# A change to a kernel

A Trainium2 kernel in Tile. Each change is traced through the code before it is run; then its result is given, and at the end why.

## The inputs

From the reference program:

~~~python
kernel_name = 'mk_macaron_d2_jaxref_r8_e0b0c8'
~~~

The reference program's inputs, by name, type and shape:

~~~text
L0_attn_x: float32 [4, 512, 128]
L0_attn_wq: float32 [128, 128]
L0_attn_wk: float32 [128, 128]
L0_attn_wv: float32 [128, 128]
L0_attn_out_w: float32 [128, 128]
L0_attn_out_b: float32 [128]
L0_ffn_q_node_w: float32 [15, 128]
L0_ffn_q_node_b: float32 [15]
L0_ffn_q_w1: float32 [16, 128, 64]
L0_ffn_q_b1: float32 [16, 64]
L0_ffn_q_w2: float32 [16, 64, 128]
L0_ffn_q_b2: float32 [16, 128]
L0_ffn_k_node_w: float32 [15, 128]
L0_ffn_k_node_b: float32 [15]
L0_ffn_k_w1: float32 [16, 128, 64]
L0_ffn_k_b1: float32 [16, 64]
L0_ffn_k_w2: float32 [16, 64, 128]
L0_ffn_k_b2: float32 [16, 128]
L0_ffn_v_node_w: float32 [15, 128]
L0_ffn_v_node_b: float32 [15]
L0_ffn_v_w1: float32 [16, 128, 64]
L0_ffn_v_b1: float32 [16, 64]
L0_ffn_v_w2: float32 [16, 64, 128]
L0_ffn_v_b2: float32 [16, 128]
L1_attn_norm_w: float32 [128]
L1_attn_W_in: float32 [128, 512]
L1_attn_conv_w: float32 [256, 4]
L1_attn_conv_b: float32 [256]
L1_attn_W_x: float32 [256, 96]
L1_attn_W_dt: float32 [64, 256]
L1_attn_b_dt: float32 [256]
L1_attn_A_log: float32 [256, 16]
L1_attn_D: float32 [256]
L1_attn_W_out: float32 [256, 128]
L1_ffn_gate_w: float32 [8, 128]
L1_ffn_gate_bias: float32 [8]
L1_ffn_w1: float32 [8, 256, 128]
L1_ffn_w2: float32 [8, 128, 256]
L1_ffn_w3: float32 [8, 256, 128]
L1_ffn_sw1: float32 [256, 128]
L1_ffn_sw2: float32 [128, 256]
L1_ffn_sw3: float32 [256, 128]
~~~

## The kernel

This version passes the check below. Parts that the changes do not touch are left out, as marked.

~~~python
from contextlib import ExitStack
from functools import partial
from itertools import cycle
import ml_dtypes
import numpy as np
import concourse.bacc as bacc
import concourse.bass as bass
import concourse.tile as tile
from concourse import mybir
from concourse._compat import with_exitstack
from concourse.bass import ts
from concourse.bass_utils import run_bass_kernel_spmd
F32 = mybir.dt.float32
# ... lines 14 to 20 left out
P = 128
B, S, D = 4, 512, 128
NT = S // P
# ... lines 24 to 31 left out
TIMES = dict(
# ... lines 33 to 50 left out
    consts=(361.2, 362.2),
    s0=(374.7, 417.7, 419.7, 505.7),
    s1=(474.9, 519.2, 521.2, 607.2),
    s2=(562.0, 605.0, 607.0, 692.9),
    s3=(653.8, 696.7, 698.7, 785.6),
    f0=(609.5, 623.7, 634.6, 687.6),
    f1=(685.4, 699.6, 705.3, 758.3),
    f2=(709.0, 723.2, 729.8, 797.5),
    f3=(766.3, 780.5, 787.5, 846.6),
)
HEAD_LAG = 0.39
HEADS, HD = 16, 8
# ... lines 63 to 76 stand in the diff
BUFS = {
# ... lines 78 to 91 stand in the diff
    const = ctx.enter_context(tc.tile_pool(name="const", bufs=1))
    wp = ctx.enter_context(tc.tile_pool(name="work", bufs=1))
    psum = ctx.enter_context(tc.tile_pool(name="psum", bufs=None, space=bass.MemoryType.PSUM))
    def bank(role):
        return psum.tile([P, S], F32, tag=role, name=role, bufs=BANKS[role])
    scratch = const.tile([P, SCRATCH], F32, tag="scratch", name="scratch")
    turns, taken_of = {}, [0]
    def tiny(shape, tag, bufs=2):
        n = int(np.prod(shape[1:]))
        if tag not in turns:
            first = taken_of[0]
            taken_of[0] += bufs * n
            assert taken_of[0] <= SCRATCH
            turns[tag] = cycle([scratch[:, first + n * i : first + n * i + n] for i in range(bufs)])
        out = next(turns[tag])
        if len(shape) == 2:
            return out
        names = "abcd"[: len(shape) - 1]
        sizes = dict(zip(names, shape[1:]))
        return out.rearrange(f"p ({' '.join(names)}) -> p {' '.join(names)}", **sizes)
    def work(role, shape=(S,), dtype=F32):
        return wp.tile([P, *shape], dtype, tag=role, name=role, bufs=BUFS[role])
    def load(name, engine, dtype=F32):
        src = t[name]
        dst = const.tile(list(src.shape), dtype, tag=f"c_{name}", name=f"c_{name}")
        engine.dma_start(out=dst, in_=src)
        return dst
    def move(out, in_):
        nc.sync.dma_start(out=out.bitcast(F32), in_=in_.bitcast(F32))
    def flat(a):
        return a if len(a.shape) == 2 else a.rearrange("p a b -> p (a b)")
    def split(hi, lo, src, by=None):
        nc.scalar.copy(hi, src)
        (by or nc.gpsimd).tensor_sub(lo, src, hi)
    def load_split(name, src, shape, alloc_hi, alloc_lo, engine, by=None):
        raw = work("stage", shape)
        engine.dma_start(out=raw, in_=src)
        split(alloc_hi, alloc_lo, raw, by)
        return raw
    def mm3(ps, lhs, rhs, start=True, stop=True):
        (lh, ll), (rh, rl) = lhs, rhs
        nc.tensor.matmul(ps, lhsT=lh, rhs=rl, start=start, stop=False)
        nc.tensor.matmul(ps, lhsT=ll, rhs=rh, start=False, stop=False)
        nc.tensor.matmul(ps, lhsT=lh, rhs=rh, start=False, stop=stop)
    kept = const.tile([P, KEPT], F32, tag="kept", name="kept")
    cut = 0
    def keep(n):
        nonlocal cut
        cut += n
        assert cut <= KEPT
        return kept[:, cut - n : cut]
    rows = keep(B * S).rearrange("p (b n d) -> p b n d", b=B, n=NT)
    x = [rows[:, b] for b in range(B)]
    nc.sync.dma_start(out=x[0], in_=t["x"][0].rearrange("(n p) d -> p n d", p=P))
    small = keep(t["small"].shape[1])
    nc.sync.dma_start(out=small, in_=t["small"])
    rounded = const.tile([P, (2 + TREES) * D + 2 * EXPERTS], F32R, tag="rounded", name="rounded")
    nodes = rounded[:, :D], rounded[:, D : 2 * D]
# ... lines 150 to 159 stand in the diff
        at[name] = small[:, col : col + n]
        col += n
    ident = at["ident"]
    def split_tree(k):
        by = nc.vector if k == 0 else None
        hi, lo = work("ring", [NCH * P], F32R), work("ring", [NCH * P], F32R)
        load_split("fff_w1", t[f"fff_w1_{k}"], [NCH * P], hi, lo, nc.sync, by)
        for part, src in enumerate((hi, lo)):
            move(t["tree_parts"][:, k, part, :], src)
        return (hi, lo), second_weights(k)
    def second_weights(k):
# ... lines 171 to 173 left out
    def second_bias(k, raw):
# ... lines 175 to 177 left out
        ps = bank("tree_tr")[:, :D]
        for c in range(NCH):
            nc.tensor.matmul(
                ps, lhsT=b1[:, c, :], rhs=raw[:, c, :], start=(c == 0), stop=(c == NCH - 1)
            )
        nc.vector.tensor_add(b2, b2, ps)
        nc.scalar.copy(fb2[:, k, :], b2)
# ... lines 185 to 190 left out
    def late_loads():
        nonlocal rope, aw, out_w, out_b
        table = const.tile([P, 2 * S + 2 * D], F32, tag="table", name="table")
        rope = table[:, : 2 * S].rearrange("p (k s) -> p k s", k=2)
# ... lines 195 to 197 left out
        for k, (hi, lo) in enumerate(aw):
            load_split("attn_w", t[f"attn_w{k}"], [D], hi, lo, nc.sync)
        out_w, out_b = table[:, 2 * S : 2 * S + D], table[:, 2 * S + D :]
        nc.sync.dma_start(out=table[:, 2 * S :], in_=t["out_wb"])
        yield
    neg_b1 = keep(TREES * NCH)
    nc.vector.tensor_scalar_mul(neg_b1, at["fff_b1"], -1.0)
    def inverse_root(out, v):
        shape = list(out.shape)
        y, s = (tiny(shape, f"{r}_{shape[1]}", 4) for r in ("root", "step"))
        nc.vector.tensor_scalar(
            y.bitcast(I32), v.bitcast(I32), -0.5, float(0x5F3759DF), ALU.mult, ALU.add
        )
        for k in range(3):
            nc.vector.tensor_mul(s, y, y)
            nc.vector.scalar_tensor_tensor(s, s, -0.5, v, ALU.mult, ALU.mult)
            nc.vector.scalar_tensor_tensor(out if k == 2 else y, s, 1.5, y, ALU.add, ALU.mult)
    def stats(b, square=False):
        st = tiny([P, NT, 6], "bn", 4)
        mv = tiny([P, NT, 2], "mv", 4)
# ... lines 218 to 222 left out
        var, rstd, shift = (tiny([P, n, NT], f"{r}_{n}", 4) for r in ("var", "rstd", "shift"))
        nc.vector.tensor_scalar_add(var[:, 0, :], mv[:, :, 1], EPS)
        if square:
            nc.vector.scalar_tensor_tensor(
                var[:, 1, :], var[:, 0, :], EPS, mv[:, :, 1], ALU.mult, ALU.add
            )
        inverse_root(rstd, var)
        mean = mv[:, :, 0].unsqueeze(1).to_broadcast([P, n, NT])
        nc.vector.scalar_tensor_tensor(shift, mean, -1.0, rstd, ALU.mult, ALU.mult)
        return [(rstd[:, k, :], shift[:, k, :]) for k in range(n)]
    def layer_norm(b, rstd, shift, on_act=False, role="ln"):
        ln = work(role)
        for i in range(NT):
            out, by, to = ln[:, ts(i, P)], rstd[:, i : i + 1], shift[:, i : i + 1]
            if on_act:
                nc.scalar.activation(out, x[b][:, i, :], AF.Identity, scale=by, bias=to)
            else:
                nc.gpsimd.tensor_scalar(out, x[b][:, i, :], by, to, ALU.mult, ALU.add)
        return ln
    def transposed(src, role):
        ps = bank(role)
        for i in range(NT):
            nc.tensor.transpose(ps[:, ts(i, P)], src[:, ts(i, P)], ident)
        return ps
    def features(src, role, scale=None):
        ps = transposed(src, role)
        hi, lo = work("xh", dtype=F32R), work("xl", dtype=F32R)
        if scale is None:
            nc.scalar.copy(hi, ps)
            nc.vector.tensor_sub(lo, ps, hi)
        else:
            nc.scalar.mul(hi, ps, scale)
            nc.vector.scalar_tensor_tensor(lo, ps, scale, hi, ALU.mult, ALU.subtract)
        return hi, lo
    def fetch_tree(k):
        w = []
        for m in range(2):
            w.append(work("ring", [NCH * P], F32R))
            move(w[m], t["tree_parts"][:, k, m, :])
        return tuple(w), second_weights(k)
    def tree_prep(b, st):
        ln = layer_norm(b, *stats(b)[0], st.call == 0)
        yield
        st.xn = xn = features(ln, "tree_tr")
        yield
        ps = bank("tree_tr")
        mm3(ps, nodes, xn)
        bits = work("bits", dtype=BF16)
        nc.vector.tensor_scalar(bits, ps, at["node_b"], 0.0, ALU.add, ALU.is_ge)
        yield
        ps = bank("tree_tr")
        nc.tensor.matmul(ps, lhsT=leafpath, rhs=bits, start=True, stop=True)
        taken = work("taken", dtype=U8)[:ALL_LEAVES]
        nc.vector.tensor_scalar(taken, ps[:ALL_LEAVES], 0.0, None, ALU.is_equal)
        rows = t["fff_taken"][st.call]
        nc.sync.dma_start(out=rows, in_=taken)
        st.masks = []
        for k in range(TREES):
            mask = work("mask", (NCH, S), U8)
            pairs = rows[k * LEAVES : (k + 1) * LEAVES].rearrange("(c l) s -> l c s", l=2)
            for m in range(2):
                nc.sync.dma_start(
                    out=mask[m * LEAF_W : (m + 1) * LEAF_W],
                    in_=pairs[m : m + 1].to_broadcast([LEAF_W, NCH, S]),
                )
            st.masks.append(mask)
        st.sel = work("sel", dtype=F32R)
        nc.vector.tensor_scalar(st.sel, ps, 0.0, None, ALU.is_equal)
    def tree_main(b, st):
        xn = st.xn
        weights = [fetch_tree(0) if st.call else tree_parts[0]]
        pairs = work("tree_q", (2, S), F32R), work("tree_k", (2, S), F32R)
        st.qk = [(m[:, 0, :], m[:, 1, :]) for m in pairs]
# ... lines 296 to 298 left out
        def first(n):
            k, c = divmod(n, NCH)
            if c == 0:
                if k + 1 < TREES:
                    if st.call:
                        weights.append(fetch_tree(k + 1))
                    else:
                        weights.append(split_tree(k + 1))
            if c == 4 and k and not st.call:
                second_bias(k, weights[k][1])
            ps = bank("start" if st.call == 0 and n < NCH and n % 2 else "tree_mm")
            mm3(ps, [m[:, ts(c, P)] for m in weights[k][0]], xn)
            full = work("full")
            nc.vector.scalar_tensor_tensor(
                full, ps, neg_b1[:, n : n + 1], st.masks[k][:, c, :], ALU.max, ALU.mult
            )
            return full
        def second(n, h):
            k, c = divmod(n, NCH)
            if c == 0:
                accs[k] = bank("tree_acc")
            acc = accs[k]
            nc.tensor.matmul(acc, lhsT=weights[k][1][:, c, :], rhs=h, start=(c == 0), stop=False)
            if c < NCH - 1:
                return
            nc.tensor.matmul(acc, lhsT=fb2[:, k, :], rhs=st.sel, start=False, stop=True)
            if k < 2:
                q = st.qk[k]
                scale = D**-0.5 if k == 0 else 1.0
                nc.scalar.mul(q[0], acc, scale)
                nc.vector.scalar_tensor_tensor(q[1], acc, scale, q[0], ALU.mult, ALU.subtract)
            else:
                st.vf = work("vf")
                nc.scalar.copy(st.vf, acc)
        later = Later(LAG)
        for n in range(TREES * NCH):
            h = first(n)
            later.step()
            later.add(partial(second, n, h))
            yield
        while later.queue:
            later.step()
            if later.queue:
                yield
    def tree_attention(b, st):
        v = work("v")
        (nc.scalar.copy if BY["v"] == "act" else nc.vector.tensor_copy)(v, transposed(st.vf, "tree_tr"))
        yield
        den, nmx = tiny([P, NT], "den"), tiny([P, NT], "nmx")
        probs = {}
        def score(i):
            ps = bank("attend")
            mm3(ps, [m[:, ts(i, P)] for m in st.qk[0]], st.qk[1])
            nc.vector.tensor_reduce(nmx[:, i : i + 1], ps, AX.X, ALU.max, negate=True)
            probs[i] = work("p")
            nc.scalar.activation(
                probs[i], ps, AF.Exp, bias=nmx[:, i : i + 1], accum_out=den[:, i : i + 1]
            )
        def turn(i):
            ps = transposed(probs[i], "attend")
            probs[i] = work("pT")
            (nc.vector.tensor_copy if i % 2 and BY["turn"] == "dve" else nc.scalar.copy)(probs[i], ps)
        def mix(i):
            out = bank("attend")[:, :D]
            for j in range(NT):
                nc.tensor.matmul(
                    out,
                    lhsT=probs[i][:, ts(j, P)],
                    rhs=v[:, ts(j, P)],
# ... lines 368 to 370 left out
            half = tiny([P, 1], "half")
            nc.vector.reciprocal(half, den[:, i : i + 1])
            nc.vector.tensor_scalar_mul(half, half, 0.5)
            nc.vector.scalar_tensor_tensor(
                x[b][:, i, :], out, half, x[b][:, i, :], ALU.mult, ALU.add
            )
        for step in range(NT + 2):
            for lag, f in enumerate((score, turn, mix)):
                if 0 <= step - lag < NT:
                    f(step - lag)
                    if step < NT + 1:
# ... lines 382 to 396 stand in the diff
        for m in range(2):
# ... lines 398 to 405 stand in the diff
        xn = features(ln, "head_tr")
        yield
        parts = work("head_q", (2, S), F32R), work("head_k", (2, S), F32R)
        for k in range(2):
            r = [work("rot"), work("rot")]
            for m in range(2):
                ps = bank("head_tr")
                mm3(ps, aw[2 * k + m], xn)
                nc.vector.tensor_mul(r[m], ps, rope[:, m, :])
                yield
            nc.gpsimd.tensor_add(r[0], r[0], r[1])
            scale = HD**-0.5 if k == 0 else 1.0
            hi, lo = parts[k][:, 0, :], parts[k][:, 1, :]
            nc.scalar.mul(hi, r[0], scale)
            nc.vector.scalar_tensor_tensor(lo, r[0], scale, hi, ALU.mult, ALU.subtract)
        ps = bank("head_tr")
        for i in range(NT):
            mm3(ps[:, ts(i, P)], [m[:, ts(i, P)] for m in xn], aw[4])
        nc.scalar.copy(
            by_head[:, b % 2, :, :, :HD], ps.rearrange("p (n h d) -> p n h d", n=NT, h=HEADS)
# ... lines 426 to 499 stand in the diff
        mixed = []
        def take():
            mixed.append(work("mixed"))
            nc.scalar.copy(mixed[0], acc)
        def turn():
# ... lines 505 to 547 stand in the diff
        yield
        oT = work("oT")
        nc.scalar.copy(oT, transposed(st.o, "head_tr"))
        yield
        ps = bank("head_tr")
        for i in range(NT):
            nc.tensor.matmul(ps[:, ts(i, P)], lhsT=oT[:, ts(i, P)], rhs=out_w, start=True, stop=True)
        nc.vector.tensor_add(flat(x[b]), flat(x[b]), ps)
    def split_experts():
        nonlocal lower
        load_split("gate_w", t["gate_w"], [EXPERTS], *gate_w, nc.sync)
        lower = keep(EXPERTS * EXPERTS).rearrange("p (a b) -> p a b", a=EXPERTS)
        nc.sync.dma_start(out=lower, in_=t["lower"])
        for e in range(EXPERTS + 1):
            w = work("moe_w", (2, 2 * INTER), F32R)
            load_split("moe", t["moe_w13"][:, e, :], [2 * INTER], w[:, 0, :], w[:, 1, :], nc.sync)
            move(t["moe_parts"][:, e], w)
            yield
    def fetch_expert(e):
# ... lines 567 to 572 left out
        move(w, t["moe_parts"][:, e])
        return w, w2
    def expert_prep(b, st):
        ln = layer_norm(b, *stats(b)[0], True)
        yield
        st.xn = xn = features(ln, "moe_tr")
        yield
        E = EXPERTS
        ps = bank("moe_tr")
        mm3(ps[:E], gate_w, xn)
        lgT = work("lgT")
        nc.scalar.copy(lgT[:E], ps[:E])
        yield
        ps = bank("moe_tr")
        for i in range(NT):
            nc.tensor.transpose(ps[:, ts(i, E)], lgT[:E, ts(i, P)], ident[:E, :E])
        lg = ps[:, : NT * E].rearrange("p (n e) -> p n e", e=E)
        def g(name, shape):
            return tiny([P, *shape], f"g_{name}", 1)
        top, tot = g("top", [NT]), g("tot", [NT])
        ex, sc, bi, rank = (g(n, [NT, E]) for n in ("ex", "sc", "bi", "rank"))
        st.comb = tiny([P, NT, E], "comb")
        gt, eq = g("gt", [NT, E, E]), g("eq", [NT, E, E])
        def over(a):
            return a.unsqueeze(2).to_broadcast([P, NT, E])
        nc.vector.tensor_reduce(top, lg, AX.X, ALU.max)
        nc.vector.tensor_sub(ex, lg, over(top))
        nc.scalar.activation(ex, ex, AF.Exp)
        nc.vector.tensor_reduce(tot, ex, AX.X, ALU.add)
        nc.vector.reciprocal(tot, tot)
        nc.vector.tensor_mul(sc, ex, over(tot))
        nc.vector.tensor_add(bi, sc, at["gate_b"].unsqueeze(1).to_broadcast([P, NT, E]))
        other = bi.unsqueeze(2).to_broadcast([P, NT, E, E])
        own = bi.unsqueeze(3).to_broadcast([P, NT, E, E])
        nc.vector.tensor_tensor(gt, other, own, ALU.is_gt)
        nc.vector.tensor_tensor(eq, other, own, ALU.is_equal)
        nc.vector.tensor_mul(eq, eq, lower.unsqueeze(1).to_broadcast([P, NT, E, E]))
        nc.vector.tensor_add(gt, gt, eq)
        nc.vector.tensor_reduce(rank, gt, AX.X, ALU.add)
        nc.vector.tensor_scalar(rank, rank, 1.5, 0.25, ALU.is_lt, ALU.mult)
        nc.vector.tensor_mul(st.comb, rank, sc)
        yield
    def expert_main(b, st, last):
        xn = st.xn
        weights = [fetch_expert(e) for e in range(AHEAD)]
        def first(e, c):
            w13 = [weights[e][0][:, k, :] for k in range(2)]
            ps1, ps3 = bank("moe_1"), bank("moe_3")
            mm3(ps1, [m[:, ts(c, P)] for m in w13], xn)
            mm3(ps3, [m[:, ts(2 + c, P)] for m in w13], xn)
            u = work(f"u{c}")
            nc.scalar.activation(u, ps1, AF.Tanh, scale=0.5)
            nc.vector.scalar_tensor_tensor(u, u, 1.0, ps1, ALU.add, ALU.mult)
            if (2 * e + c) % POOL_E[0] < POOL_E[1]:
                v = work("v3")
                nc.scalar.copy(v, ps3)
# ... lines 629 to 632 left out
        def second(e, h):
            w2 = weights[e - e % 4][1]
            acc = bank("moe_acc")
            for i in range(NT):
                for c in range(2):
                    nc.tensor.matmul(
                        acc[:, ts(i, P)],
                        lhsT=h[c][:, ts(i, P)],
# ... lines 641 to 644 left out
            if e < EXPERTS:
                y = work("y")
                for i in range(NT):
                    nc.scalar.mul(y[:, ts(i, P)], acc[:, ts(i, P)], st.comb[:, i, e : e + 1])
                nc.gpsimd.tensor_add(flat(x[b]), flat(x[b]), y)
            else:
                nc.vector.scalar_tensor_tensor(
                    flat(x[b]), acc, 0.25, flat(x[b]), ALU.mult, ALU.add
                )
        later = Later(LAG_EXPERT)
        for e in range(EXPERTS + 1):
            if e + AHEAD < EXPERTS + 1:
                weights.append(fetch_expert(e + AHEAD))
            h = []
            for c in range(2):
                h.append(first(e, c))
                later.step()
                yield
            later.add(partial(second, e, h))
        while later.queue:
            later.step()
            if later.queue:
                yield
        if last:
            store(b)
    def state_consts():
# ... lines 671 to 673 left out
        w_dt = flat(all_w[:, 4:6, :])
# ... lines 675 to 678 left out
        A = keep(2 * NST)
        nc.scalar.activation(A, at["A_log"], AF.Exp)
        nc.vector.tensor_scalar_mul(A, A, -1.0)
        taps = keep(10)
        nc.vector.tensor_scalar_mul(taps, at["conv"], 0.5)
        nc.vector.tensor_scalar_mul(w_out, w_out, 0.5)
        return A, taps
    def state_prep(b, st, consts):
        _, taps = consts()
# ... lines 688 to 690 left out
        nc.gpsimd.tensor_add(flat(x[b]), flat(x[b]), ln)
        yield
        xn = features(hid, "state", at["norm_w"])
        yield
        xs, sz = work("xs", (2, S)), work("sz", (2, S))
        st.xs, st.sz = xs, sz
        for c in range(2):
            ps = bank("state")
            mm3(ps, [m[:, ts(c, P)] for m in w_in], xn)
            tap = taps[:, c * 4 : c * 4 + 4]
            cv = work("conv")
            if BY["conv"] == "act":
                nc.scalar.activation(cv, ps, AF.Identity, scale=tap[:, 3:4], bias=taps[:, 8 + c : 9 + c])
            else:
                nc.vector.tensor_scalar(cv, ps, tap[:, 3:4], taps[:, 8 + c : 9 + c], ALU.mult, ALU.add)
            for k in range(1, 4):
                nc.vector.scalar_tensor_tensor(
                    cv[:, k:], ps[:, : S - k], tap[:, 3 - k : 4 - k], cv[:, k:], ALU.mult, ALU.add
                )
            nc.scalar.activation(xs[:, c, :], cv, AF.Tanh)
            nc.vector.scalar_tensor_tensor(xs[:, c, :], xs[:, c, :], 1.0, cv, ALU.add, ALU.mult)
            yield
        for c in range(2):
            ps = bank("state")
            mm3(ps, [m[:, ts(2 + c, P)] for m in w_in], xn)
            nc.scalar.activation(sz[:, c, :], ps, AF.Tanh, scale=0.5)
            nc.vector.scalar_tensor_tensor(sz[:, c, :], sz[:, c, :], 1.0, ps, ALU.add, ALU.mult)
            yield
        ps = bank("state")
# ... lines 720 to 722 left out
        nc.scalar.copy(xd, ps)
        yield
        st.bcs = bcs = work("bcs", (GROUPS, 2, S))
        rows = t["bc_rows"][b]
        nc.sync.dma_start(out=rows.rearrange("n k s -> (n k) s"), in_=xd[RANK : RANK + 2 * NST])
        for q in range(GROUPS):
            src = rows[q * OF_GROUP : (q + 1) * OF_GROUP]
            nc.sync.dma_start(
                out=bcs[:, q], in_=src.unsqueeze(0).to_broadcast([CH, OF_GROUP, 2, S])
            )
        yield
        u, e = work("dt", (2, S)), work("dtx", (2, S))
        pos = work("pos", (2, S))
        for c in range(2):
            ps = bank("state")
            nc.tensor.matmul(ps, lhsT=w_dt[:, ts(c, P)], rhs=xd, start=True, stop=True)
            b_dt = at["b_dt"][:, c : c + 1]
            nc.scalar.activation(e[:, c, :], ps, AF.Abs, bias=b_dt)
            if BY["pos"] == "act":
                nc.scalar.activation(pos[:, c, :], ps, AF.Relu, bias=b_dt)
            else:
                nc.vector.tensor_scalar(pos[:, c, :], ps, b_dt, 0.0, ALU.add, ALU.max)
            yield
        nc.scalar.activation(e, e, AF.Exp, scale=-1.0)
        if BY["one"] == "act":
            nc.scalar.add(u, e, 1.0)
# ... lines 749 to 752 left out
        nc.gpsimd.tensor_sub(pos, pos, e)
        by = nc.gpsimd if BY["plus"] == "pool" else nc.vector
        for c in range(2):
            by.tensor_add(u[:, c, :], u[:, c, :], pos[:, c, :])
        dt, dtx = u, e
        nc.gpsimd.tensor_mul(dtx, dt, xs)
        yield
        for c in range(2):
            for m, src in enumerate((dt, dtx)):
                nc.sync.dma_start(out=t["state_rows"][b, c, m], in_=src[:, c, :])
        yield
    def spread(out, rows):
        nc.sync.dma_start(out=out, in_=rows.unsqueeze(1).to_broadcast([CH, OF_GROUP, S]))
    def state_main(b, st, consts):
        A = consts()[0]
        xs, sz, bcs = st.xs, st.sz, st.bcs
        accs = {}
        def sums(c, q, hs):
            if q == 0:
                accs[c] = bank("state_acc")
# ... lines 773 to 780 left out
        def close(c):
            nc.vector.scalar_tensor_tensor(
                xs[:, c, :], xs[:, c, :], at["D"][:, c : c + 1], accs[c], ALU.mult, ALU.add
            )
            nc.gpsimd.tensor_mul(xs[:, c, :], xs[:, c, :], sz[:, c, :])
        later = Later(LAG_STATE)
        for c in range(2):
            dt, dtx = work("dts", (4, S)), work("dtxs", (4, S))
            rows = t["state_rows"][b, c].rearrange("m (g r) s -> m g r s", r=CH)
            for g in range(4):
                for m, to in enumerate((dt, dtx)):
                    spread(to[:, g, :], rows[m, g])
            for q in range(GROUPS):
                hs = []
                for g in range(4):
                    k = (4 * c + g) * GROUPS + q
                    dA, h = bank("decay"), work("states")
                    hs.append(h)
                    nc.scalar.activation(dA, dt[:, g, :], AF.Exp, scale=A[:, k : k + 1])
                    nc.vector.tensor_mul(h, dtx[:, g, :], bcs[:, q, 0, :])
                    nc.vector.tensor_tensor_scan(h, dA, h, 0.0, ALU.mult, ALU.add)
                    nc.gpsimd.tensor_mul(h, h, bcs[:, q, 1, :])
                    later.step()
                    yield
                later.add(partial(sums, c, q, hs))
                if q == GROUPS - 1:
                    later.add(partial(close, c))
        while later.queue:
            later.step()
            yield
        ps = bank("state_tr")
        for i in range(NT):
            for c in range(2):
                nc.tensor.matmul(
                    ps[:, ts(i, P)],
                    lhsT=xs[:, c, ts(i, P)],
# ... lines 817 to 820 left out
        nc.vector.tensor_add(flat(x[b]), flat(x[b]), ps)
# ... lines 822 to 825 left out
    def job(start, end, steps, gen, *after):
        jobs.append(Job(start, end, steps, gen, after))
        return jobs[-1]
    def once(f):
        made = []
        def get():
            if not made:
                made.append(f())
            return made[0]
        return get
    def early(f):
        f()
        yield
    heads, states = once(head_consts), once(state_consts)
    done = [None] * B
    def needs(*a):
        return [j for j in a if j is not None]
    def add_tree(name):
        b, (p0, p1, m0, m1, a0, a1) = int(name[1]), TIMES[name]
        st = State()
        st.call = next(calls)
# ... lines 847 to 872 stand in the diff
        b, (p0, p1, m0, m1) = int(name[1]), TIMES[name]
        st = State()
        p = job(p0, p1, 4, expert_prep(b, st), *needs(done[b]))
        steps = 2 * (EXPERTS + 1) + LAG_EXPERT
        done[b] = job(m0, m1, steps, expert_main(b, st, name[0] == "f"), p)
    def add_state(name):
        b, (p0, p1, m0, m1) = int(name[1]), TIMES[name]
        st = State()
        p = job(p0, p1, 13, state_prep(b, st, states), *needs(done[b]))
        done[b] = job(m0, m1, 33 + LAG_STATE, state_main(b, st, states), p)
    job(*TIMES["loads"], 1, late_loads())
    if stages > 2:
        job(*TIMES["split"], EXPERTS + 1, split_experts())
    if stages > 4:
        job(*TIMES["consts"], 1, early(states))
    layers = dict(T=add_tree, h=add_head, t=add_tree, e=add_expert, s=add_state, f=add_expert)
    for layer, add in list(layers.items())[:stages]:
        for name in sorted((n for n in TIMES if n[0] == layer and n[1:].isdigit()), key=lambda n: TIMES[n][0]):
            add(name)
# ... lines 892 to 900 left out
class Later:
    def __init__(self, lag):
        self.lag, self.queue = lag, []
    def add(self, call, more=0):
        self.queue.append([self.lag + more, call])
# ... lines 906 to 915 left out
        self.start, self.end, self.steps, self.gen, self.after = start, end, steps, gen, after
# ... lines 917 to 920 left out
        for a in self.after:
            while not a.done:
                a.step()
        try:
            next(self.gen)
        except StopIteration:
            self.done = True
        self.k += 1
SMALL = [
    ("ident", P),
    ("node_b", 1),
# ... lines 932 to 938 stand in the diff
    ("D", 2),
]
def _head_rows():
    rows = []
    for u in range(2):
        for j in range(4):
            for d in range(HD):
                for g in range(2):
                    rows.append((u * HALF + 2 * j + g) * HD + d)
    return np.array(rows)
def _rounded(v):
    m, e = np.frexp(np.asarray(v, np.float64))
    return np.ldexp(np.rint(m * 4096) / 4096, e)
def _constants():
    f = np.float32
    leafpath = np.zeros((P, P), f)
    leafpath[CONST_ROW, ALL_LEAVES:LEAF_LO] = 1.0
    leafpath[CONST_ROW, LEAF_LO + ALL_LEAVES :] = 1.0
    for k in range(TREES):
        for leaf in range(LEAVES):
            node = 0
            for d in range(DEPTH):
                right = leaf >> (DEPTH - 1 - d) & 1
                for base in (0, LEAF_LO):
                    leafpath[k * NODES + node, base + k * LEAVES + leaf] += -1.0 if right else 1.0
                    leafpath[CONST_ROW, base + k * LEAVES + leaf] += right
                node = 2 * node + 1 + right
    rows = _head_rows()
    half = D // 2
    freqs = f(1.0) / f(10000.0) ** (np.arange(half, dtype=f) / f(half))
    ang = freqs[:, None] * np.arange(S, dtype=f)[None, :]
# ... lines 970 to 992 stand in the diff
    for p in range(P):
# ... lines 994 to 1007 stand in the diff
        out = np.zeros((rows, cols), f)
        out[: m.shape[0], : m.shape[1]] = m
# ... lines 1010 to 1016 stand in the diff
    fb2 = np.zeros((P, TREES, D), f)
    for k in range(TREES):
        arrays[f"fff_w1_{k}"] = fff["w1"][k].transpose(1, 0, 2).reshape(D, LEAVES * LEAF_W)
        arrays[f"fff_w2_{k}"] = by_chunk(fff["w2"][k].reshape(LEAVES * LEAF_W, D))
        for base in (0, LEAF_LO):
            fb2[base + k * LEAVES : base + (k + 1) * LEAVES, k] = fff["b2"][k]
    arrays["fff_b2"] = fb2
    b1 = np.zeros((NCH, TREES, 2, LEAF_W, P), f)
    for k in range(TREES):
        for leaf in range(LEAVES):
            for base in (0, LEAF_LO):
                b1[leaf // 2, k, leaf % 2, :, base + k * LEAVES + leaf] = fff["b1"][k][leaf]
    arrays["fff_b1"] = b1.transpose(2, 3, 1, 0, 4).reshape(P, TREES * NCH, P)
    rows = _head_rows()
    for k, n in enumerate(("wq", "wk")):
        w = a[f"L0_attn_{n}"]
        arrays[f"attn_w{2 * k}"] = w[rows].T
        arrays[f"attn_w{2 * k + 1}"] = w[(rows + D // 2) % D].T
    arrays["attn_w4"] = a["L0_attn_wv"].T
    out_b = np.broadcast_to(a["L0_attn_out_b"], (P, D))
    arrays["out_wb"] = np.concatenate([a["L0_attn_out_w"].T, out_b], axis=1)
    arrays["gate_w"] = a["L1_ffn_gate_w"].T
    w13 = [np.concatenate([a[f"L1_ffn_w{n}"], a[f"L1_ffn_sw{n}"][None]]) for n in "13"]
    arrays["moe_w13"] = np.concatenate(w13, axis=1).transpose(2, 0, 1)
    w2 = np.concatenate([a["L1_ffn_w2"], a["L1_ffn_sw2"][None]])
    arrays["moe_w2"] = by_chunk(w2.transpose(0, 2, 1).reshape(-1, D))
    arrays["w_in"] = a["L1_attn_W_in"]
    w = arrays["state_w"]
    w_x = a["L1_attn_W_x"]
    pairs = w_x[:, RANK:].reshape(DIN, 2, NST).swapaxes(1, 2).reshape(DIN, 2 * NST)
    w[:, 0:2] = by_chunk(padded(np.concatenate([w_x[:, :RANK], pairs], axis=1), DIN, P))
    w[:, 2:4] = by_chunk(a["L1_attn_W_out"])
    w[:, 4:6] = padded(a["L1_attn_W_dt"], P, DIN).reshape(P, 2, P)
    parts = {
        "ident": np.eye(P, dtype=f),
        "fff_b1": np.concatenate([v.reshape(-1, P) for v in fff["b1"]]).T,
# ... lines 1053 to 1059 stand in the diff
        "b_dt": by_chunk(a["L1_attn_b_dt"]),
        "A_log": a["L1_attn_A_log"].reshape(-1, CH, GROUPS, OF_GROUP).transpose(1, 3, 0, 2).reshape(P, -1),
        "D": by_chunk(a["L1_attn_D"]),
    }
    assert all(parts[n].shape == (P, k) for n, k in SMALL)
    arrays["small"] = np.concatenate([parts[n] for n, _ in SMALL], axis=1)
    return {n: np.ascontiguousarray(v) for n, v in arrays.items()}
def build(arrays, stages=6):
    nc = bacc.Bacc("TRN2", target_bir_lowering=False, num_devices=1)
    t = {
        n: nc.dram_tensor(f"in_{n}", v.shape, mybir.dt.from_np(v.dtype), kind="ExternalInput").ap()
        for n, v in arrays.items()
# ... lines 1072 to 1074 left out
    t["fff_taken"] = nc.dram_tensor("fff_taken", (2 * B, ALL_LEAVES, S), U8).ap()
    t["bc_rows"] = nc.dram_tensor("bc_rows", (B, NST, 2, S), F32).ap()
    t["maxima"] = nc.dram_tensor("maxima", (B, 2, 2, 2, 4 * NT, P), F32R).ap()
    t["state_rows"] = nc.dram_tensor("state_rows", (B, 2, 2, P, S), F32).ap()
    t["out"] = nc.dram_tensor("out", (B, S, D), F32, kind="ExternalOutput").ap()
# ... lines 1080 to 1082 left out
def kernel(**inputs):
    arrays = _arrays({n: np.asarray(v) for n, v in inputs.items()})
    nc = build(arrays)
    r = run_bass_kernel_spmd(nc, [{f"in_{n}": v for n, v in arrays.items()}], core_ids=[0])
    return r.results[0]["out"]
~~~

## The check

Each version is built for the chip and then run in the instruction-level simulator with its race detector on. The run must end, and the outputs must be finite and agree with the reference within bounds. A version can fail by a data race, a semaphore race, a deadlock, NaN or inf, wrong values, a read of memory that it has not written, or a refusal by the build. The simulator fills memory that was never written with NaN and refuses most reads of bytes that still belong to an earlier tile. Tile gives a tile its slot at its first write; tiles of one tag take their slots in the order in which the code first writes them, while other ready work may be reordered; a deadlock over slots is found when the kernel is built.

## Change 1, to the kernel above

~~~diff
--- before.py
+++ after.py
@@ -63,14 +63,14 @@
 HALF = HEADS // 2
 V_COLS = (HEADS - 1) * (HD + 1) + 32
 FAR = 2.0**100
-R_BIAS, R_HH, R_LH, R_HL, R_MAX = 0, 24, 56, 88, 120
+R_HH, R_LH, R_HL, R_MAX, R_HEAD = 6, 14, 22, 30, 32
 EXPERTS, INTER = 8, 256
 NST, RANK = 16, 64
 DIN = 256
 SCRATCH = 1280
 KEPT = 2880
 AHEAD = 5
-LAG, LAG_MIX, LAG_EXPERT, LAG_STATE = 5, 4, 3, 5
+LAG, LAG_MIX, LAG_EXPERT, LAG_STATE = 5, 2, 3, 5
 OF_GROUP = 4
 GROUPS = NST // OF_GROUP
 CH = P // OF_GROUP
@@ -78,14 +78,14 @@
     **dict(ring=8, stage=5, b1=1, b2=1, ln=3, xh=1, xl=4),
     **dict(bits=1, taken=2, mask=2, sel=3, full=8, tree_q=1, tree_k=2),
     **dict(vf=1, v=1, p=3, pT=3),
-    **dict(q_bias=4, k_bias=2, bias=3, vv=2, rot=1, head_q=3, head_k=2, km=6, maxima=2),
+    **dict(q_bias=4, k_bias=4, bias=2, vv=2, rot=1, head_q=3, head_k=2, maxima=2),
     **dict(pt=6, mixed=2, o=3, oT=2),
     **dict(moe_w=1, lgT=1, u0=4, u1=3, y=2, v3=3),
     **dict(hid=1, xs=3, sz=2, conv=1, xd=1, bcs=1, dt=3, dtx=2, pos=2, dts=2, dtxs=2, states=8),
 }
 BY = dict(conv="act", pos="act", one="act", plus="dve", v="act", turn="dve", end="dve")
 POOL_E = (9, 1)
-BANKS = dict(start=3, tree_tr=3, tree_mm=3, tree_acc=1, attend=2, head_tr=1, head_max=1, head_turn=1, head_acc=1, head_sc=2, moe_tr=1, moe_1=3, moe_3=2, moe_acc=2, state=2, decay=2, state_acc=1, state_tr=1)
+BANKS = dict(start=3, tree_tr=3, tree_mm=3, tree_acc=1, attend=2, head_tr=1, head_max=2, head_turn=1, head_acc=1, head_sc=2, moe_tr=1, moe_1=3, moe_3=2, moe_acc=2, state=2, decay=2, state_acc=1, state_tr=1)
 @with_exitstack
 def macaron(ctx: ExitStack, tc: tile.TileContext, t: dict, stages: int = 6):
     nc = tc.nc
@@ -150,10 +150,9 @@
     fb2 = rounded[:, 2 * D : (2 + TREES) * D].rearrange("p (k d) -> p k d", k=TREES)
     gate_w = rounded[:, -2 * EXPERTS : -EXPERTS], rounded[:, -EXPERTS:]
     load_split("nodes", t["nodes"], [P], *nodes, nc.scalar)
-    whole = keep((3 * P + S) // 2).bitcast(BF16)
+    whole = keep((P + S) // 2).bitcast(BF16)
     nc.scalar.dma_start(out=whole, in_=t["whole"])
-    leafpath, ident_h, future_t = (whole[:, ts(k, P)] for k in range(3))
-    future = whole[:, 3 * P :]
+    leafpath, future = whole[:, :P], whole[:, P:]
     at = {}
     col = 0
     for name, n in SMALL:
@@ -382,15 +381,17 @@
                         yield
     def head_consts():
         qs, ks = [], []
-        for n, lst, name in ((4, qs, "q_bias"), (2, ks, "k_bias")):
-            for u in range(n):
-                stack = work(name, (2, S), F32R)
-                nc.gpsimd.memset(stack.bitcast(F32), 1.0)
-                for g in range(2):
-                    raw = work("bias")
-                    nc.sync.dma_start(out=raw[:R_HH], in_=t[name][u % 2, g])
-                    nc.scalar.copy(stack[:R_HH, g, :], raw[:R_HH])
-                lst.append(stack)
+        for u in range(2):
+            for lst, name in ((ks, "k_bias"), (qs, "q_bias")):
+                raw = work("bias", (2, S))
+                nc.gpsimd.memset(raw, 1.0)
+                for j in range(4):
+                    nc.sync.dma_start(
+                        out=raw[R_HEAD * j : R_HEAD * j + R_HH], in_=t[name][u, j]
+                    )
+                for row in range(2):
+                    lst.append(work(name, (2, S), F32R))
+                    nc.scalar.copy(lst[-1], raw)
         vv = work("vv", (2, NT, V_COLS))
         nc.gpsimd.memset(vv, 0.0)
         by_head = vv[:, :, :, : HEADS * (HD + 1)].rearrange("p m n (h c) -> p m n h c", h=HEADS)
@@ -398,8 +399,8 @@
             nc.gpsimd.memset(by_head[:, m, :, :, HD:], 1.0)
         return qs, ks, (vv, by_head)
     def head_prep(b, st, consts):
-        all_qs, _, (_, by_head) = consts()
-        st.qs = all_qs[b % 2 * 2 : b % 2 * 2 + 2]
+        all_qs, all_ks, (_, by_head) = consts()
+        st.qs, st.ks = (a[b % 2 :: 2] for a in (all_qs, all_ks))
         ln = layer_norm(b, *stats(b)[0])
         nc.gpsimd.tensor_add(x[b], x[b], out_b.unsqueeze(1).to_broadcast([P, NT, D]))
         yield
@@ -426,74 +427,90 @@
         )
         st.parts = [m[:, k, :] for m in parts for k in range(2)]
         yield
-    def head_stack(b, st, consts, u):
-        ks = consts()[1]
+    def head_stack(b, st, u):
         qh, ql, kh, kl = st.parts
-        half = slice(u * 64, u * 64 + 64)
-        for row, q, k in ((R_HH, qh, kh), (R_LH, ql, kh), (R_HL, qh, kl)):
-            move(ks[u][row : row + 32], k[half])
-            move(st.qs[u][row : row + 32], q[half])
-        yield
-    def head_keys(b, st, consts, u, g):
-        ks = consts()[1]
-        km = st.km[u, g] = [work("km", (2, S), F32R) for _ in range(2)]
         for j in range(4):
-            nc.gpsimd.tensor_scalar(
-                km[j // 2][:, j % 2, :], ks[u][:, g, :], at["head"][:, j : j + 1], 0.0, ALU.mult, ALU.add
+            own = slice(u * 64 + j * 16, u * 64 + j * 16 + 16)
+            for row, q, k in ((R_HH, qh, kh), (R_LH, ql, kh), (R_HL, qh, kl)):
+                to = slice(R_HEAD * j + row, R_HEAD * j + row + HD)
+                move(st.ks[u][to], k[own])
+                move(st.qs[u][to], q[own])
+        yield
+    def of_head(stack, w, n, rows=R_HEAD):
+        j, g = 2 * w + n // 2, n % 2
+        return stack[R_HEAD * j : R_HEAD * j + rows, g, :]
+    ONE_EACH = ((0,), (2,)), ((1,), (3,))
+    TWO_EACH = (((0, 1), (2, 3)),)
+    def in_turn(banks):
+        return [(m, js[k]) for k in range(len(banks[0])) for m, js in enumerate(banks)]
+    def products(role, banks, width, lhs, rhs):
+        views = [
+            bank(role)[:, : len(js) * width].rearrange("p (h k) -> p h k", h=len(js))
+            for js in banks
+        ]
+        for m, n in in_turn(banks):
+            k = banks[m].index(n)
+            nc.tensor.matmul(
+                views[m][:, k, :],
+                lhsT=lhs(n),
+                rhs=rhs(n),
+                start=(k == 0),
+                stop=(k == len(banks[m]) - 1),
             )
-        yield
-    def head_scores(b, st, u, g):
-        qs, km = st.qs[u], st.km[u, g]
-        nmx = st.nmx[u, g] = tiny([P, 4, NT], "hmax", 3)
+        return views
+    def head_scores(b, st, u, w):
+        qs, ks = st.qs[u], st.ks[u]
+        nmx = st.nmx[u, w] = tiny([P, 4, NT], "hmax", 3)
         for i in range(NT):
             kw = (i + 1) * P
-            each = 2 if i < 2 else 1
-            for j0 in range(0, 4, each):
-                if i + j0:
+            for m, banks in enumerate(TWO_EACH if i < 2 else ONE_EACH):
+                if i + m:
                     yield
-                view = bank("head_max")[:, : each * kw].rearrange("p (h k) -> p h k", h=each)
-                nc.tensor.matmul(
-                    view,
-                    lhsT=qs[:R_MAX, g, ts(i, P)],
-                    rhs=km[j0 // 2][:R_MAX, j0 % 2 : j0 % 2 + each, :kw],
-                    start=True,
-                    stop=True,
+                views = products(
+                    "head_max",
+                    banks,
+                    kw,
+                    lambda n: of_head(qs, w, n, R_MAX)[:, ts(i, P)],
+                    lambda n: of_head(ks, w, n, R_MAX)[:, :kw],
                 )
-                for n in range(each):
-                    nc.vector.tensor_tensor_reduce(
-                        view[:, n, :],
-                        view[:, n, :],
-                        future[:, S - kw :],
-                        -1.0,
-                        float(np.finfo(np.float32).max),
-                        ALU.add,
-                        ALU.min,
-                        nmx[:, j0 + n, i : i + 1],
-                    )
-    def head_maxima(b, st, u, g):
+                for view, js in zip(views, banks):
+                    for k, n in enumerate(js):
+                        nc.vector.tensor_tensor_reduce(
+                            view[:, k, :],
+                            view[:, k, :],
+                            future[:, S - kw :],
+                            -1.0,
+                            float(np.finfo(np.float32).max),
+                            ALU.add,
+                            ALU.min,
+                            nmx[:, n, i : i + 1],
+                        )
+    def head_maxima(b, st, u, w):
         ps = bank("head_turn")[: 4 * NT, :P]
-        nc.tensor.transpose(ps, flat(st.nmx[u, g]), ident)
+        nc.tensor.transpose(ps, flat(st.nmx[u, w]), ident)
         parts = work("maxima", (2, P), F32R)[: 4 * NT]
         nc.scalar.copy(parts[:, 0, :], ps)
         nc.vector.tensor_sub(parts[:, 1, :], ps, parts[:, 0, :])
-        rows = t["maxima"][b, u, g]
+        rows = t["maxima"][b, u, w]
         move(rows.rearrange("k r s -> r k s"), parts)
-        move(st.qs[u][R_MAX:, g, :], rows.rearrange("k (j n) s -> (k j) (n s)", n=NT))
+        for n in range(4):
+            to = of_head(st.qs[u], w, n)[R_MAX:]
+            move(to, rows[:, ts(n, NT), :].rearrange("k n s -> k (n s)"))
         yield
     mix_later = Later(LAG_MIX)
-    def head_mix(b, st, consts, u, g):
+    def head_mix(b, st, consts, u, w):
         vv = consts()[2][0]
-        km, qs = st.km[u, g], st.qs[u]
-        if (u, g) == (0, 0):
+        ks, qs = st.ks[u], st.qs[u]
+        if (u, w) == (0, 0):
             st.o = work("o")
         acc = bank("head_acc")
         def mix(kt, prob):
-            for j in range(4):
-                h = u * HALF + 2 * j + g
+            for n in range(4):
+                h = u * HALF + 4 * w + n
                 nc.tensor.matmul(
-                    acc[32 * j : 32 * j + 32, kt * P :],
+                    acc[32 * n : 32 * n + 32, kt * P :],
                     lhsT=vv[:, b % 2, kt, h * (HD + 1) : h * (HD + 1) + 32],
-                    rhs=prob[j],
+                    rhs=prob[n],
                     start=(kt == 0),
                     stop=(kt == NT - 1),
                 )
@@ -505,43 +522,38 @@
             ps = transposed(mixed[0], "head_turn").rearrange("p (n j c) -> p n j c", n=NT, j=4)
             rden = tiny([P, NT, 4], "rden")
             nc.vector.reciprocal(rden, ps[:, :, :, HD])
-            view = st.o.rearrange("p (n u j g d) -> p n u j g d", n=NT, u=2, j=4, g=2)
+            view = st.o.rearrange("p (n u w j d) -> p n u w j d", n=NT, u=2, w=2, j=4)
             nc.vector.tensor_mul(
-                view[:, :, u, :, g, :],
+                view[:, :, u, w, :, :],
                 ps[:, :, :, :HD],
                 rden.unsqueeze(3).to_broadcast([P, NT, 4, HD]),
             )
         for kt in range(NT):
-            n = S - kt * P
-            prob = []
-            each = (1, 1, 2, 4)[kt]
-            for j0 in range(0, 4, each):
-                view = bank("head_sc")[:, : each * n].rearrange("p (h k) -> p h k", h=each)
-                for j in range(each):
-                    nc.tensor.matmul(
-                        view[:, j, :],
-                        lhsT=km[(j0 + j) // 2][:, (j0 + j) % 2, ts(kt, P)],
-                        rhs=qs[:, g, kt * P :],
-                        start=(j == 0),
-                        stop=False,
+            width = S - kt * P
+            prob = {}
+            for banks in ONE_EACH if kt < 2 else TWO_EACH:
+                views = products(
+                    "head_sc",
+                    banks,
+                    width,
+                    lambda n: of_head(ks, w, n)[:, ts(kt, P)],
+                    lambda n: of_head(qs, w, n)[:, kt * P :],
+                )
+                for view, js in zip(views, banks):
+                    pt = work("pt")[:, : len(js) * width].rearrange("p (h k) -> p h k", h=len(js))
+                    nc.scalar.activation(pt, view, AF.Exp)
+                    own = pt[:, :, :P]
+                    nc.gpsimd.affine_select(
+                        own, own, [[0, len(js)], [1, P]], ALU.is_ge, 0.0, 0, -1
                     )
-                nc.tensor.matmul(
-                    view[:, :, :P],
-                    lhsT=ident_h,
-                    rhs=future_t.unsqueeze(1).to_broadcast([P, each, P]),
-                    start=False,
-                    stop=True,
-                )
-                pt = work("pt")[:, : each * n].rearrange("p (h k) -> p h k", h=each)
-                nc.scalar.activation(pt, view, AF.Exp)
-                prob += [pt[:, j, :] for j in range(each)]
+                    prob.update({n: pt[:, k, :] for k, n in enumerate(js)})
                 mix_later.step()
-                if j0 + each == 4:
+                if len(prob) == 4:
                     mix_later.add(partial(mix, kt, prob))
                     if kt == NT - 1:
                         mix_later.add(take)
                         mix_later.add(turn, 1)
-                if (kt, j0) != (NT - 1, 0):
+                if kt < NT - 1:
                     yield
     def head_end(b, st):
         mix_later.flush()
@@ -847,26 +859,23 @@
         p = job(p0, p1, 4, tree_prep(b, st), *needs(done[b]))
         m = job(m0, m1, TREES * NCH + LAG, tree_main(b, st), p)
         done[b] = job(a0, a1, 3 * NT, tree_attention(b, st), m)
-    keys, mixes = [], []
+    mixes = []
     def add_head(name):
         b, (p0, p1, start, end) = int(name[1]), TIMES[name]
         st = State()
-        st.km, st.nmx = {}, {}
+        st.nmx = {}
         quad = (end - start) / 4
         p = job(p0, p1, 6, head_prep(b, st, heads), *needs(done[b]))
         for q in range(4):
             u, g = q // 2, q % 2
             s0 = start + quad * q
             if g == 0:
-                p = job(
-                    s0 - 11, s0 - 10, 1, head_stack(b, st, heads, u), p, *keys[-3:-2], *mixes[-6:-5]
-                )
-            keys.append(job(s0 - 6, s0 - 5, 1, head_keys(b, st, heads, u, g), p))
-            a = job(s0, s0 + quad, 11, head_scores(b, st, u, g), keys[-1])
+                p = job(s0 - 11, s0 - 10, 1, head_stack(b, st, u), p, *mixes[-7:-6])
+            a = job(s0, s0 + quad, 6, head_scores(b, st, u, g), p)
             s0 += quad
             m = job(s0 + 0.1 * quad, s0 + quad, 1, head_maxima(b, st, u, g), a)
             s0 += quad * HEAD_LAG
-            mixes.append(job(s0, s0 + quad, 11, head_mix(b, st, heads, u, g), m, *mixes[-1:]))
+            mixes.append(job(s0, s0 + quad, 6, head_mix(b, st, heads, u, g), m, *mixes[-1:]))
         s0 += quad * 1.25
         done[b] = job(s0, s0 + 0.25 * quad, 3, head_end(b, st), mixes[-1])
     def add_expert(name):
@@ -932,7 +941,6 @@
     ("fff_b1", TREES * NCH),
     ("gate_b", EXPERTS),
     ("norm_w", 1),
-    ("head", 4),
     ("conv", 10),
     ("b_dt", 2),
     ("A_log", 2 * NST),
@@ -970,23 +978,19 @@
     sin, cos = np.sin(ang), np.cos(ang)
     rope = np.stack([np.concatenate([cos, cos]), np.concatenate([-sin, sin])], axis=1)[rows]
     pos = np.arange(S, dtype=np.float64)
-    q_bias = np.zeros((2, 2, R_HH, S), np.float64)
-    k_bias = np.zeros((2, 2, R_HH, S), np.float64)
-    for c in range(6):
-        k_bias[:, :, 4 * c : 4 * c + 4] = pos if c in (0, 3) else 1.0
+    q_bias = np.zeros((2, 4, R_HH, 2, S), np.float64)
+    k_bias = np.zeros((2, 4, R_HH, 2, S), np.float64)
+    for c in range(R_HH):
+        k_bias[:, :, c] = pos if c in (0, 3) else 1.0
     for h in range(HEADS):
         u, j, g = h // HALF, h % HALF // 2, h % 2
         slope = np.float64(f(2.0 ** (-8.0 * (h + 1) / HEADS)))
         up = _rounded(slope)
         for c, part in ((0, up), (3, slope - up)):
-            q_bias[u, g, 4 * c + j] = part
             lost = -part * pos
-            q_bias[u, g, 4 * (c + 1) + j] = _rounded(lost)
-            q_bias[u, g, 4 * (c + 2) + j] = lost - _rounded(lost)
-    row = np.arange(P)
-    of_row = np.where(row < R_HH, row % 4, (row - R_HH) % 32 // HD)
-    of_row[R_MAX:] = row[R_MAX:] % 4
-    head = (of_row[:, None] == np.arange(4)).astype(f)
+            q_bias[u, j, c, g] = _rounded(part)
+            q_bias[u, j, c + 1, g] = _rounded(lost)
+            q_bias[u, j, c + 2, g] = _rounded(lost - _rounded(lost))
     k_after_q = np.triu(np.full((P, P), -FAR, f), 1)
     lower = np.tril(np.ones((EXPERTS, EXPERTS), f), -1)
     gather = np.zeros((P, P), f)
@@ -994,14 +998,14 @@
         gather[p, p // OF_GROUP] = 1.0
     return {
         "whole": np.concatenate(
-            [leafpath, np.eye(P, dtype=f), k_after_q.T, np.zeros((P, S - P), f), k_after_q], axis=1
+            [leafpath, np.zeros((P, S - P), f), k_after_q], axis=1
         ).astype(ml_dtypes.bfloat16),
         "rope": rope.astype(f),
         "q_bias": q_bias.astype(f),
         "k_bias": k_bias.astype(f),
         "lower": np.broadcast_to(lower, (P, EXPERTS, EXPERTS)),
         "state_w": np.concatenate([np.zeros((P, 6, P), f), gather.reshape(P, 1, P)], axis=1),
-    }, head
+    }
 def _arrays(a):
     f = np.float32
     def padded(m, rows, cols):
@@ -1010,7 +1014,7 @@
         return out
     def by_chunk(v):
         return v.reshape(-1, P, *v.shape[1:]).swapaxes(0, 1)
-    arrays, head = _constants()
+    arrays = _constants()
     arrays["x"] = a["L0_attn_x"]
     fff = {n: [a[f"L0_ffn_{k}_{n}"] for k in "qkv"] for n in ("node_w", "node_b", "w1", "b1", "w2", "b2")}
     arrays["nodes"] = padded(np.concatenate(fff["node_w"]).T, P, P)
@@ -1053,7 +1057,6 @@
         "node_b": padded(np.concatenate(fff["node_b"])[:, None], P, 1),
         "gate_b": np.broadcast_to(a["L1_ffn_gate_bias"], (P, EXPERTS)),
         "norm_w": a["L1_attn_norm_w"][:, None],
-        "head": head,
         "conv": np.concatenate(
             [by_chunk(a["L1_attn_conv_w"]).reshape(P, -1), by_chunk(a["L1_attn_conv_b"])], axis=1
         ),
~~~

### Trace

1. The diff, hunk by hunk.
 - Constants: bias rows go to 6, head rows to 6/14/22, maxima rows to 30, with 32 rows a head; `LAG_MIX` 4 to 2.
 - `BUFS`: `km` goes, `k_bias` 2 to 4, `bias` 3 to 2. `BANKS`: `head_max` 1 to 2.
 - `whole`: loses `ident_h` and `future_t`.
 - `head_consts`: stacks laid out 32 partitions per pair j.
 - `head_prep`/`head_stack`: `st.ks` per row, 8-row moves. `head_keys` is removed.
 - `products`, `head_scores`: row-tiled matmuls into two banks.
 - `head_maxima`: four moves into rows 30..31 of a block.
 - `head_mix`: scores by `products`, the mask by `affine_select` after Exp.
 - `add_head`: job dependencies and step counts.
 - Host arrays: new `q_bias`/`k_bias` shapes; `head` and two parts of `whole` go.

2. `whole`. `keep((P + S) // 2)` gives 320 fp32, or 640 bf16. The host concatenates 128 + 384 + 128 = 640 columns. `future = whole[:, P:]` is 512 wide, and `future[:, S - kw :]` ends in the triangle, as its use needs. `KEPT` use only falls. Closed.

3. Stacks. For each u and name, `raw` is [128,2,512], set to 1.0; then rows 32j..32j+5 come from `t[name][u, j]`, of shape [6,2,512]. Two copies give lists ordered u0r0, u0r1, u1r0, u1r1. `a[b % 2 :: 2]` picks u0 and u1 of one row. Four tiles per name fit `q_bias=4`, `k_bias=4`. Each third `bias` tile waits for the copies of the first, which come earlier in the code. All 32 rows of a block are defined: 6 bias, 24 head, 2 maxima. `ks` rows 30 and 31 remain 1.0.
 Space: `km` frees 6 x 4 KiB; `k_bias` adds 8 KiB and `bias` 2 KiB. The total falls.

4. `head_stack`. Source `k[own]` is [16,512]; target is [8,2,512]. Are the elements in matching order? `_head_rows` nests u, j, d, g, so row `u*64+j*16+2*d+g` goes to partition d, slot g. For u=1, j=3 the source is rows 112..127 and the target rows start at 96+6. Both sides have 8192 elements in that order. The former move also paired [32,2,512] with [64,512]. Order matches.

5. Rewriting a stack for a later head. With `mixes` of length 4i at q=0, `mixes[-7:-6]` is entry 4i-7; for i=2 that is entry 1, the last u=0 mix of head job 0. At q=2, length 10, it is entry 3, the last u=1 mix. For i=1 both slices are empty, and the other row is used. This assumes the jobs run in b order; the h times are left out. Deferred `mix` calls read only `prob` and `vv`, so a stack is not read after its job is done. Tile adds the waits for the emitted order.

6. Row tiles and PSUM. Operands start at partition 0, 32, 64 or 96 with K=30 or 32; the Trainium skill's TensorE page allows those row positions. Can two row tiles write one bank together? `ONE_EACH` puts n=0 and n=2 in separate banks, then 1 and 3. `TWO_EACH` puts n=0,1 (both j=2w) in the first and n=2,3 (both j=2w+1) in the second. Every bank tile therefore has one row tile, which is the condition set for row tiles sharing a bank. A reused slot waits for its readers.
 Start flags: order (0,0),(1,2),(0,1),(1,3). The first write in each bank clears the bits; the second lands on other columns with clear bits and overwrites. Widths: 2 x 256 = 512 at most, or one of 512. One bank suffices.

7. `head_scores` runs i=0,1 with one group and i=2,3 with two: 6 steps, matching the job's 6. Every head n of 0..3 gets `nmx[:, n, i]`. `flat` makes rows n*4+i, and `rows[:, ts(n, NT), :]` gives [2,512] for rows 30..31 of head n. Query order holds. Score matmuls read only 30 rows, so they do not touch the maxima rows.

8. Probability slots. kt=0 writes tiles 1..4, kt=1 tiles 5..8, with `pt=6`. Tile 7 needs tile 1 freed by `mix(0)`, which the code emits after it if two steps of lag remain. Is that a cycle? `mix(0)` needs tiles 1..4, `vv` and `head_acc`, none of which waits on tile 7; other ready work may pass it. The body of `Later.step` is left out, but no cycle is shown. `head_sc=2` fits one pair at a time. How all PSUM roles share eight banks is not settled by the printed lines.

9. Head indices in `mix`. `of_head` gives j=2w+n//2, g=n%2, so h = 8u+2j+g = 8u+4w+n, as `vv` is indexed. The output view `(n u w j d)` is 4*2*2*4*8 = 512. Correct.

10. The mask. Before, `future_t` added -2^100 to future keys before Exp. Now `nc.scalar.activation(pt, view, AF.Exp)` runs over unmasked diagonal blocks, then `affine_select` keeps q - k >= 0 and fills 0.0. GpSimd touches `pt` in SBUF, which is legal; pattern [0,len],[1,128] with channel multiplier -1 keeps the right triangle.
 What does Exp see for future keys? The host gives a bias of slope*(k - q): `k_bias` rows 0 and 3 hold `pos`, and the `lost` rows hold -slope*q. The maximum subtracted is taken with `future` added, so only over keys k <= q.
 Head 0 has slope 2^(-8/16) = 0.7071. At kt=0, q=0, k=127 the bias is 127*0.7071 = 89.80. Query 0 has only key 0, so the maximum is its own score. The argument is 89.80 + s(0,127) - s(0,0).

11. Does that exceed fp32? ln(3.4028e38) = 88.72. Inf results unless s(0,127) - s(0,0) is below about -1.08. At k=126 the bias is 89.10, giving inf when the difference is above -0.38; k=125 gives 88.39, needing above +0.33. Query 1 with key 127 also has 89.10. Four batches and four diagonal blocks each repeat these chances. Small scores make inf certain at (0,127); scores of spread near 1 make at least one inf very likely. Head 1 has slope 0.5 and reaches only 63.5, so it is safe.

12. Does the inf spread? `affine_select` replaces the element rather than multiplying it, so the `mix` matmul receives 0.0 if the select is a plain choice. The output could then be finite. The inf is nonetheless written to `pt` by the ScalarE instruction and read by GpSimd, so a check of values on the way meets it there. The removed mask kept these arguments near -2^100, where Exp gives 0.

13. Weighing. Layout, indices and row tiles close on printed lines; slots and job order rest partly on left-out lines. Two points stay open: PSUM sharing under two-bank groups, and whether an intermediate inf alone is refused. The clear fault is Exp over unmasked future keys of head 0, whose ALiBi bias reaches 89.8 against a limit of 88.7. The forecast is that a non-finite value appears in the first diagonal block of head 0 and stops the run; if only the outputs are tested, the select would hide it and the version would pass.

Verdict before the run: it produces NaN or inf (chance of passing: 30 in 100).

### Result

The version produced NaN or inf.

~~~text
NonfiniteError: dt.float32@head_sc_1121_set:[[512, 128], [1, 512]]_acted has 6 nonfinite elements, 0.0091552734375%
~~~

## Trying a fix

Steps 10 to 12 hold: `AF.Exp` meets future keys before `affine_select`. The message's 6 nonfinite elements of 128 x 512 (0.00916 %) are in the output from a `head_sc` tile. The diagonal block's exponents need a bound before Exp; allowed keys stay near or below 0.

~~~diff
--- before.py
+++ after.py
@@ -542,4 +542,6 @@
                 for view, js in zip(views, banks):
                     pt = work("pt")[:, : len(js) * width].rearrange("p (h k) -> p h k", h=len(js))
+                    diag = view[:, :, :P]
+                    nc.vector.tensor_scalar(diag, diag, 60.0, None, ALU.min)
                     nc.scalar.activation(pt, view, AF.Exp)
                     own = pt[:, :, :P]
~~~

Every future key lies in the first 128 columns of a view, so Exp gives at most about 1.1e26 there, and `affine_select` then puts 0.0. Allowed exponents are far below 60 and stay unchanged. No tile or bank is added; the VectorE write in PSUM is 4 bytes wide and ordered by Tile. Left are a deadlock from the shifted schedule and wrong values later in the heads, which the early stop may have hidden. Chance of passing: 83 in 100.

The patched version passed the check.

The run confirms that Exp over the unbounded diagonal blocks was the fault, and that no second one stood behind it in the simulator; the patched version was not run on a chip. The patch cures it: no masked exponent passes 60, and `affine_select` still zeroes those keys. Every value that the bound changes is one that the select replaces, so if the select is a plain choice the outputs are the same with and without the patch, and what it removes is the Inf in `pt` itself. It gives up nothing of the change but adds a VectorE pass over PSUM between the matmuls and Exp, for the heads with gentler slopes too, whose bias cannot overflow alone.

## Why change 1 failed

The deciding rule comes from the message: a non-finite activation result stops the run, though the select would overwrite it later. Before the change, the matmul of `ident_h` with `future_t` added -2^100 to the masked keys, so Exp gave 0 there.

The overflow follows from the code's arithmetic. Whether a chip's output would suffer is not run and is open.

The trace in hindsight. Steps 10 and 11 decided it, and they hold. The result settles the doubt in steps 12 and 13: an Inf on the way is refused even though the select would replace it. Steps 5 and 8 rested on left-out lines, the h times and the body of `Later.step`. The patched version keeps that job order, `pt=6`, `LAG_MIX` of 2, the two-bank groups and the select after Exp, so the PSUM and slot doubts did not fail in the simulator; for a chip that is not run.

To carry over. When a causal mask moves from before Exp to after it while the subtracted maximum still covers only allowed keys, compute the largest exponent, bias and score difference together, that a masked key can reach, and compare it with 88.72.
